# A change to a kernel

A Trainium2 kernel in Tile. Each change is traced through the code before it is run; then its result is given, and at the end why.

## The inputs

From the reference program:

~~~python
kernel_name = 'mk_gnn_resnorm_d1_gnn_r16_0762b3'
~~~

The reference program's inputs, by name, type and shape:

~~~text
x: float32 [512, 768]
src: int32 [16896]
dst: int32 [16896]
L0_gnn_W1: float32 [768, 6144]
L0_gnn_a_src1: float32 [8, 768]
L0_gnn_a_dst1: float32 [8, 768]
L0_gnn_b1: float32 [6144]
L0_gnn_W2: float32 [6144, 768]
L0_gnn_a_src2: float32 [1, 768]
L0_gnn_a_dst2: float32 [1, 768]
L0_gnn_b2: float32 [768]
~~~

## The kernel

This version passes the check below. Parts that the changes do not touch are left out, as marked.

~~~python
from contextlib import ExitStack
import concourse.bass as bass
import concourse.tile as tile
from concourse import mybir
from concourse._compat import with_exitstack
from concourse.masks import make_identity
F32 = mybir.dt.float32
F16 = mybir.dt.float16
BF16 = mybir.dt.bfloat16
I32 = mybir.dt.int32
U16 = mybir.dt.uint16
AF = mybir.ActivationFunctionType
ALU = mybir.AluOpType
AX = mybir.AxisListType
NEG_SLOPE = 0.2
EPS_DEN = 1e-16
EPS_LN = 1e-5
NO_EDGE = -1e30
TINY = 1e-18
def kernel_body(tc: tile.TileContext, *args):
    with ExitStack() as ctx:
        flags = ctx.enter_context(tc.tile_pool(name="flags", bufs=1))
        ctx.enter_context(tc.manual_schedule())
        flag = flags.tile([1, 1], I32, name="flag")
        again = gat_pass(tc, flag, *args)
        with tc.If(again != 0, label="again"):
            gat_pass(tc, None, *args)
# ... lines 28 to 44 left out
):
    nc = tc.nc
    P = 128
    N, D = x.shape
    H = a_src1.shape[0]
    E = src.shape[0]
    NT = N // P
    DC = D // P
    HALF = D // 2
    EC = E // P
    EH = EC // 2
    HK = DC // 2
    HN = N // 2
    SQ = 32
    L, R = slice(0, HALF), slice(HALF, D)
    assert N == NT * P and NT == 4 and D == DC * P and E == EC * P and EC == 2 * EH and EH <= P
    assert N <= 512 and HALF <= 512 and DC == 2 * HK
    const = ctx.enter_context(tc.tile_pool(name="const", bufs=1))
    keep = ctx.enter_context(tc.tile_pool(name="keep", bufs=1))
    wpool = ctx.enter_context(tc.tile_pool(name="weights", bufs=1))
    hpool = ctx.enter_context(tc.tile_pool(name="hpool", bufs=2))
    small = ctx.enter_context(tc.tile_pool(name="small", bufs=4))
    qpool = ctx.enter_context(tc.tile_pool(name="qpool", bufs=4))
    drows = ctx.enter_context(tc.tile_pool(name="drows", bufs=2, space=bass.MemoryType.DRAM))
    xdram = ctx.enter_context(tc.tile_pool(name="xdram", bufs=1, space=bass.MemoryType.DRAM))
    counting = ExitStack()
    ohp = counting.enter_context(tc.tile_pool(name="onehot", bufs=1))
    tr = ctx.enter_context(tc.tile_pool(name="tr", bufs=2, space=bass.MemoryType.PSUM))
    bc = ctx.enter_context(tc.tile_pool(name="bc", bufs=1, space=bass.MemoryType.PSUM))
    mm = counting.enter_context(tc.tile_pool(name="mm0", bufs=3, space=bass.MemoryType.PSUM))
    held = counting.enter_context(tc.tile_pool(name="held", bufs=2, space=bass.MemoryType.PSUM))
    def row_bcast(ap_row):
        return bass.AP(tensor=ap_row.tensor, offset=ap_row.offset, ap=[[0, P], [1, D]])
    idx_i = ohp.tile([EH, 2, 2, P], I32, name="idx_i")
    for j, v in enumerate((dst, src)):
        nc.sync.dma_start(idx_i[:, j], v.rearrange("(r c p) -> c r p", p=P, c=EH))
    def load_x():
        t_ = hpool.tile([P, NT, D], F32, name="hs")
        for t in range(NT):
            nc.sync.dma_start(t_[:, t, :], x[t * P:(t + 1) * P, :])
        return t_
    W1, W2, A = {}, {}, {}
    def load_w(W, h, slot, m):
        t1 = w1_halves[1] if slot == "w1" else wpool.tile([P, HK, HALF], F32, name=f"{slot}t1")
        upper = m[:HK * P, :].rearrange("(k p) d -> p k d", p=P)
        nc.sync.dma_start(t1, upper[:, :, L])
        nc.gpsimd.dma_start(t1, upper[:, :, R], accum_op=ALU.add)
        rows_ = w1_rows if slot == "w1" else wpool.tile([P, DC, D], F32, name=f"{slot}r")
# ... lines 93 to 95 left out
        def rest():
            nc.gpsimd.dma_start(W[h][0][:, :, R], m[HK * P:, R].rearrange("(k p) d -> p k d", p=P),
                                accum_op=ALU.add)
        return rest
    TH = 2 * P
    def third(rows_, k, n):
        return rows_[:, 2 * k:2 * k + 2, n * TH:(n + 1) * TH]
    def square(t_, j):
        return t_[:, j * 2 * TH:(j + 1) * 2 * TH].rearrange("p (k n) -> p k n", k=2)
    CHUNKS = {"w1": ((0, 3), (2, 5), (1, 4)), "w2": ((0, 1), (2, 3), (4, 5))}
    def add_up(o, i):
        nc.gpsimd.dma_start(o, i, accum_op=ALU.add)
    def thirds_of(m, slot, flat, rows_):
        chunks = CHUNKS[slot]
        def part(k, n):
            lo, hi = chunks[k]
            return m[lo * P:(hi + 1) * P, n * TH:(n + 1) * TH].rearrange("(k p) d -> p k d", p=P)[:, ::hi - lo]
        def load_rows(k):
            for j, c in enumerate(chunks[k]):
                nc.sync.dma_start(rows_[:, 2 * k + j, :], m[c * P:(c + 1) * P, :])
        def load_pairs():
            pair_ = flat(1)
            for j, (p, k0, k1, n) in enumerate((("P13", 0, 2, 2), ("P12", 0, 1, 0))):
                B_[p] = square(pair_, j)
                nc.sync.dma_start(B_[p], part(k0, n))
                add_up(B_[p], part(k1, n))
        def load_four(*names):
            four = flat(4)
            for j, p in enumerate(("P11", "P10")):
                B_[p] = square(four, j)
                if p in names:
                    nc.sync.dma_start(B_[p], part(0, 1))
            add_up(B_["P11"], part(1, 1))
        raw = {(k, n): third(rows_, k, n) for k in range(3) for n in range(3)}
        B_ = dict(P8=raw[0, 2], P9=raw[0, 0], P5=raw[0, 1], P14=raw[2, 1], P4=raw[2, 0], P0=raw[1, 2], P3=raw[2, 2],
                  P7=raw[1, 0], P1=raw[1, 1])
        def op(o, a, b, how):
            def do():
                if o in ("P6", "P2"):
                    B_[o] = square(flat(2), ("P6", "P2").index(o))
                nc.vector.tensor_tensor(B_[o], B_[a], B_[b], op=how)
            return do
# ... lines 138 to 141 left out
    def load_thirds(h):
        tiles = {}
        def flat(j):
            if j not in tiles:
                tiles[j] = wpool.tile([P, HK, HALF], F32, name=f"w2t{j}").rearrange("p k n -> p (k n)")
            return tiles[j]
        rows_ = wpool.tile([P, DC, D], F32, name="w2r")
# ... lines 149 to 156 left out
    def load_second(h):
        B_, part, load_rows, load_pairs, load_four, ops = thirds_of(w2[h * D:(h + 1) * D, :], "w1", w1_sums.get, w1_rows)
        def load_rest():
            load_rows(2)
            add_up(B_["P14"], part(0, 1))
            load_rows(1)
            add_up(B_["P1"], part(1, 2))
            add_up(B_["P0"], B_["P12"])
            load_four("P11", "P10")
            add_up(B_["P10"], B_["P1"])
        ops["P7"] = lambda: add_up(B_["P7"], B_["P6"])
        return B_, ops, load_pairs, lambda: load_rows(0), load_rest
    def load_w1(h, slot="w2"):
        return load_w(W1, h, slot, w1[:, h * D:(h + 1) * D])
    def load_w2(h, slot):
        return load_w(W2, h, slot, w2[h * D:(h + 1) * D, :])
    def load_a(h, a_s, a_d):
        A[h] = []
        for name, a in (("a_s", a_s), ("a_d", a_d)):
            v = wpool.tile([P, D], F32, name=name)
            nc.sync.dma_start(v, row_bcast(a))
            A[h].append(v)
    x_sb = hpool.tile([P, NT, D], F32, name="hs")
    w1_rows = wpool.tile([P, DC, D], F32, name="w1r")
    w1_halves = {j: wpool.tile([P, HK, HALF], F32, name=f"w1t{j}") for j in (1, 2, 4)}
    w1_sums = {j: t_.rearrange("p k n -> p (k n)") for j, t_ in w1_halves.items()}
    W1[0] = [w1_rows[:, :HK], w1_rows[:, HK:]]
    def block(m, r, cols):
        return m[r * HK * P:(r + 1) * HK * P, cols].rearrange("(k p) d -> p k d", p=P)
# ... lines 186 to 196 left out
    b1_rows = ohp.tile([H * DC, P], F32, name="b1_rows")
# ... lines 198 to 201 left out
    def sums_by_dma(W_, m, slot):
        lo_, hi_, t1_ = W_
        t2, t4 = (w1_halves[j] if slot == "w1" else wpool.tile([P, HK, HALF], F32, name=f"{slot}t{j}") for j in (2, 4))
        for t_, cols in ((t2, R), (t4, L)):
            nc.sync.dma_start(t_, block(m, 1, cols))
        additions = [lambda: nc.gpsimd.dma_start(t2, t1_, accum_op=ALU.add),
                     lambda: nc.gpsimd.dma_start(t4, t2, accum_op=ALU.add)]
        return dict(P1=lo_[:, :, L], P2=hi_[:, :, L], P3=hi_[:, :, R], P4=t4, P5=t1_, P6=t2,
                    P7=lo_[:, :, R]), additions
    B0, additions0 = sums_by_dma(W1[0], w1_0, "w1")
    load_a(0, a_src1[0], a_dst1[0])
    zeros = ohp.tile([P, 512], BF16, name="zeros")
    nc.vector.memset(zeros, 0.0)
    idle = bc.tile([P, 512], F32, name="bc")
    def keep_warm(n):
        for _ in range(n):
            nc.tensor.matmul(idle, zeros[:, :P], zeros, start=True, stop=True)
    keep_warm(7)
    nodes = ohp.tile([P, N], F16, name="nodes")
    nc.gpsimd.iota(nodes, pattern=[[1, N]], base=0, channel_multiplier=0,
                   allow_small_or_imprecise_dtypes=True)
    ident = const.tile([P, P], F32, name="ident")
    make_identity(nc, ident)
    eps_ln = const.tile([P, 1], F32, name="eps_ln")
    nc.vector.memset(eps_ln, EPS_LN)
    ones = const.tile([P, 1], F32, name="ones")
    nc.vector.memset(ones, 1.0)
    picks = const.tile([P, 2], F32, name="picks")
# ... lines 230 to 232 left out
    far = const.tile([P, 1], F32, name="far")
    nc.vector.memset(far, -NO_EDGE)
    tiny = const.tile([P, 1], F32, name="tiny")
    nc.vector.memset(tiny, TINY)
    wide = keep.tile([P, 2, SQ], F32, name="wide")
    nc.vector.memset(wide, 0.0)
    xT = keep.tile([P, DC, N], F32, name="xT")
    def turn_x(t, r):
        ps = mm.tile([P, 512], F32, name="mm")
        for k in range(HK):
            nc.tensor.transpose(ps[:, k * P:(k + 1) * P], x_sb[:, t, (r * HK + k) * P:(r * HK + k + 1) * P], ident)
        nc.scalar.copy(xT[:, r * HK:(r + 1) * HK, t * P:(t + 1) * P],
                       ps[:, :HALF].rearrange("p (k n) -> p k n", n=P))
    general = flag is None
    idx_f = ohp.tile([EH, 2, 2, P], F32, name="idx_f")
    if general:
        nc.vector.tensor_copy(idx_f, idx_i)
        idx = ohp.tile([P, 2, EC], F32, name="idx")
        psi = tr.tile([P, 512], F32, name="tr")
        for j in range(2):
            for r in range(2):
                nc.tensor.transpose(psi[:, (2 * j + r) * EH:(2 * j + r + 1) * EH], idx_f[:, j, r, :],
                                    ident[:EH, :EH])
        nc.vector.tensor_copy(idx, psi[:, :2 * EC].rearrange("p (j c) -> p j c", j=2))
    else:
        B = 32
        blocks = []
        for c in range(EC):
            m = (c + 0.5) * P * N / E
            b = int(m // B)
            slack = 2 + 16 * (m / N * (1 - m / N)) ** 0.5
            lo, hi = b - (m - b * B < slack), b + ((b + 1) * B - m < slack)
            blocks.append(range(max(lo, 0), min(hi, N // B - 1) + 1))
        assert max(map(len, blocks)) <= 2
        QC = EC // NT
        QW = QC + QC % 2
        base = ohp.tile([P, 2, EC], F32, name="base")
        rel = ohp.tile([P, 2, NT, QW], F16, name="rel")
        for k in range(2):
            firsts = [b[k] if k < len(b) else None for b in blocks]
            lo = 0
            while lo < EC:
                hi = lo + 1
                while hi < EC and firsts[hi] == firsts[lo]:
                    hi += 1
                nc.gpsimd.memset(base[:, k, lo:hi], float(2 * N if firsts[lo] is None else firsts[lo] * B))
                lo = hi
        if QW > QC:
            nc.gpsimd.memset(rel[:, :, :, QC:], -1.0)
        offsets = ohp.tile([P, B, 2, QW], F16, name="offsets")
        nc.vector.tensor_copy(offsets.rearrange("p b k c -> p b (k c)"),
                              nodes[:, :B].unsqueeze(2).to_broadcast([P, B, 2 * QW]))
        nc.vector.tensor_copy(idx_f, idx_i)
        turn_x(0, 0)
        turn_x(1, 0)
        psi = tr.tile([P, 512], F32, name="tr")
        for j in range(2):
            for r in range(2):
                nc.tensor.transpose(psi[:, j * EC + r * EH:j * EC + (r + 1) * EH], idx_f[:, j, r, :], ident[:EH, :EH])
        nc.vector.tensor_tensor(rel[:, :, :, :QC],
                                psi[:, :EC].rearrange("p (q c) -> p q c", c=QC).unsqueeze(1).to_broadcast([P, 2, NT, QC]),
                                base.rearrange("p k (q c) -> p k q c", c=QC), op=ALU.subtract)
        idx = ohp.tile([P, EC], F32, name="idx")
        nc.vector.tensor_copy(idx, psi[:, EC:2 * EC])
    cnt = keep.tile([P, NT, N], F32, name="cnt")
    absent = keep.tile([P, NT, N], BF16, name="absent")
    xS = keep.tile([P, 3, HK, HN], F32, name="xS")
    scr = keep.tile([P, D], BF16, name="scr")
    V = keep.tile([P, DC, 2], F32, name="V")
    V2 = keep.tile([P, DC], F32, name="V2")
    al2 = keep.tile([P, 2, NT], F32, name="al2")
    own2 = keep.tile([P, NT], F32, name="own2")
    def left(aT, s):
        a11, a12 = aT[:, :HK, :HN], aT[:, HK:, :HN]
        a21, a22 = aT[:, :HK, HN:], aT[:, HK:, HN:]
        tt = nc.vector.tensor_tensor
        return dict(P1=a11, P2=a12, P3=s[:, 2], P4=a22, P5=s[:, 0], P6=s[:, 1], P7=a21), [
            lambda: tt(s[:, 0], a21, a22, op=ALU.subtract),
            lambda: tt(s[:, 1], s[:, 0], a11, op=ALU.subtract),
            lambda: tt(a21, a11, a21, op=ALU.subtract),
            lambda: tt(s[:, 2], a12, s[:, 1], op=ALU.add),
        ]
    def right(W_, slot):
        lo, hi, t1 = W_
        b11, t3, b21, b22 = lo[:, :, L], lo[:, :, R], hi[:, :, L], hi[:, :, R]
        t2, t4 = (w1_halves[j] if slot == "w1" else wpool.tile([P, HK, HALF], F32, name=f"{slot}t{j}") for j in (2, 4))
        tt = nc.vector.tensor_tensor
        return dict(P1=b11, P2=b21, P3=b22, P4=t4, P5=t1, P6=t2, P7=t3), [
            lambda: tt(t2, t1, b22, op=ALU.add),
            lambda: tt(t4, t2, b21, op=ALU.add),
        ]
    def product(ps, A_, B_, p, i, start, between=None):
        for k in range(HK):
            if between and k == HK - 1:
                between()
            nc.tensor.matmul(ps[:, :HALF], A_[p][:, k, i * P:(i + 1) * P], B_[p][:, k, :],
                             start=start and k == 0, stop=k == HK - 1, skip_group_check=True)
    HS, AL, BC = {}, {}, {}
    def new_alpha(h):
        AL[h] = (wide[:, h % 2, :NT], small.tile([P, NT], F32, name="al_d"))
    def half_logits(h, t):
        return [lambda al=al, a=a, sign=sign: nc.vector.scalar_tensor_tensor(
            scr, HS[h][:, t, :], sign, a, op0=ALU.mult, op1=ALU.mult, accum_out=al[:, t:t + 1])
            for al, a, sign in zip(AL[h], A[h], (1.0, -1.0))]
    def logits(h, feats, t):
        for al, a, sign in zip(AL[h], A[h], (1.0, -1.0)):
            nc.vector.scalar_tensor_tensor(scr, feats[:, t, :], sign, a, op0=ALU.mult,
                                           op1=ALU.mult, accum_out=al[:, t:t + 1])
    def projection(h, XA, B_):
        HS[h] = hpool.tile([P, NT, D], F32, name="hs")
        new_alpha(h)
        return by_halves(HS[h], XA, B_)
    def by_halves(hs, XA, B_):
        bank = {}
        tt = nc.vector.tensor_tensor
        def pair(p, i, start, empty):
            def multiply():
                if start:
                    bank[i] = mm.tile([P, 512], F32, name="mm")
                product(bank[i], XA, B_, p, i, start)
            return multiply, lambda: empty(i, bank[i][:, :HALF])
        steps = [
            ("P1", True, lambda i, ps: nc.scalar.copy(hs[:, 2 + i, L], ps)),
            ("P2", False, lambda i, ps: nc.scalar.copy(hs[:, i, L], ps)),
            ("P6", True, lambda i, ps: tt(hs[:, i, R], hs[:, 2 + i, L], ps, op=ALU.add)),
            ("P7", True, lambda i, ps: tt(hs[:, 2 + i, R], hs[:, i, R], ps, op=ALU.add)),
            ("P4", False, lambda i, ps: tt(hs[:, 2 + i, L], hs[:, i, R], ps, op=ALU.add)),
# ... lines 360 to 363 left out
    STEPS = dict(P8=("a", (1, 2), 1.0), P13=("x", (1, 2), -1.0), P9=("b", (1, 0), 1.0), P2=("y", (0, 0), 1.0),
# ... lines 365 to 367 left out
    def by_thirds(dest, A_, B_, order, fresh, by_dma=()):
        bank, begun, free = {}, set(), list(passed)
        def out(o):
            return dest[:, 2 * o[0]:2 * o[0] + 2, o[1] * TH:(o[1] + 1) * TH]
        def step(p):
# ... lines 373 to 375 left out
            def multiply(between=None):
                first = chain not in bank
                if first:
                    bank[chain] = mm.tile([P, 512], F32, name="mm")
                for i in range(2):
                    for k in range(2):
                        if between and i == k == 1:
                            between()
                        nc.tensor.matmul(bank[chain][:, i * TH:(i + 1) * TH], A_[p][:, k, i * P:(i + 1) * P], B_[p][:, k, :],
                                         start=first and i == k == 0, stop=k == 1, skip_group_check=True)
            def empty():
                ps = bank[chain].rearrange("p (i n) -> p i n", i=2)
                if copied:
                    nc.scalar.activation(out(o), ps, AF.Copy, scale=sign)
                elif p in by_dma:
                    free.append(free.pop(0))
                    part = free[-1].rearrange("p (i n) -> p i n", i=2)
                    nc.scalar.activation(part, ps, AF.Copy, scale=sign)
                    nc.gpsimd.dma_start(out(o), part, accum_op=ALU.add)
                else:
                    nc.vector.tensor_tensor(out(o), out(o), ps, op=ALU.add if sign > 0 else ALU.subtract)
            return multiply, empty
        return [step(p) for p in order]
    def project_by_thirds(h, A_, B_):
        HS[h] = hpool.tile([P, NT, D], F32, name="hs")
        new_alpha(h)
        return by_thirds(HS[h], A_, B_, ("P8", "P13", "P9", "P2", "P4", "P12", "P6", "P0", "P1", "P10", "P5", "P14", "P11", "P7", "P3"),
                         True)
    def second_by_thirds(h, A_, B_):
        return by_thirds(h2, A_, B_, ("P13", "P2", "P8", "P4", "P12", "P9", "P6", "P0", "P1", "P14", "P10", "P5", "P11", "P7", "P3"),
                         False, ("P13", "P2", "P8", "P0", "P7", "P3") if h + 2 < H else ("P13", "P2", "P8", "P0"))
    def second(A_, B_):
        bank = {}
        def pair(p, i, start, acc, new):
            def multiply(between=None):
                if start:
                    bank[i] = mm.tile([P, 512], F32, name="mm")
                product(bank[i], A_, B_, p, i, start, between)
            def empty():
                a, ps = acc(i), bank[i][:, :HALF]
                if new:
                    nc.scalar.copy(a, ps)
                else:
                    nc.vector.tensor_tensor(a, a, ps, op=ALU.subtract if p == "P7" else ALU.add)
            return multiply, empty
        steps = [
            ("P1", True, lambda i: u2[:, i, :], True),
            ("P2", False, lambda i: h2[:, i, L], False),
# ... lines 424 to 428 left out
        ]
        return [pair(p, i, *rest) for p, *rest in steps for i in range(2)]
    def weight_sums():
        nc.vector.tensor_tensor(W1[0][2], W1[0][0][:, :, L], W1[0][0][:, :, R], op=ALU.add)
        additions0[0]()
        nc.gpsimd.dma_start(W1[0][0][:, :, R], block(w1_0, 1, R), accum_op=ALU.add)
        additions0[1]()
        load_w1(1, "w2")()
        B_, additions1 = sums_by_dma(W1[1], w1[:, D:2 * D], "w2")
        for f in additions1:
            f()
        return B_
    b1T = const.tile([P, H * DC], F32, name="b1T")
    nb1T = const.tile([P, H * DC], F32, name="nb1T")
    def counted(t, ps):
        nc.scalar.copy(cnt[:, t, :], ps[:, :N])
        nc.scalar.activation(absent[:, t, :], ps[:, :N], AF.Relu, bias=far, scale=NO_EDGE)
    deferred = []
    def counted_by_steps(t, ps):
        steps = ohp.tile([P, N + 1], F32, name="steps")
        nc.scalar.activation(steps[:, 1:], ps[:, :N], AF.Copy, scale=0.5)
        nc.scalar.activation(steps[:, :1], ps[:, N - 1:N], AF.Copy, scale=-0.5)
        nc.vector.tensor_tensor(cnt[:, t, :], steps[:, 1:], steps[:, :N], op=ALU.subtract)
        deferred.append(lambda: nc.scalar.activation(absent[:, t, :], cnt[:, t, :], AF.Relu, bias=far, scale=NO_EDGE))
    def first_projection(h, XA, B_, between):
        HS[h] = hs = hpool.tile([P, NT, D], F32, name="hs")
        new_alpha(h)
        bank = {}
        def step(p, over, i, out, op):
            def multiply():
                if over is None:
                    bank[p, i] = (held if p == "P1" else mm).tile([P, 512], F32, name="held" if p == "P1" else "mm")
                else:
                    bank[p, i] = bank[over, i]
                product(bank[p, i], XA, B_, p, i, over is None)
            def empty():
                ps, o = bank[p, i][:, :HALF], out(i)
                if op is None:
                    nc.scalar.copy(o, ps)
                else:
                    nc.vector.tensor_tensor(o, o, ps, op=op)
            return multiply, empty, op is not None
        steps = [
            ("P1", None, lambda i: hs[:, i, L], None),
            ("P2", None, lambda i: hs[:, i, L], ALU.add),
            ("P5", None, lambda i: hs[:, 2 + i, R], None),
            ("P3", "P5", lambda i: hs[:, i, R], None),
            ("P6", "P1", lambda i: hs[:, i, R], ALU.subtract),
            ("P7", "P1", lambda i: hs[:, 2 + i, R], ALU.subtract),
            ("P4", "P1", lambda i: hs[:, 2 + i, L], None),
        ]
        def firsts():
            for k in range(HK):
                if k == HK - 1:
                    between()
                for i in range(2):
                    if k == 0:
                        bank["P1", i] = held.tile([P, 512], F32, name="held")
                    nc.tensor.matmul(bank["P1", i][:, :HALF], XA["P1"][:, k, i * P:(i + 1) * P], B_["P1"][:, k, :],
                                     start=k == 0, stop=k == HK - 1, skip_group_check=True)
        items = [step(p, over, i, out, op) for p, over, out, op in steps for i in range(2)]
        for i, multiply in enumerate((firsts, lambda: None)):
            items[i] = (multiply, *items[i][1:])
        return items
    def spread(h):
        BC[h] = tr.tile([P, 512], F32, name="tr")
        for t in range(NT):
            nc.tensor.transpose(BC[h][:, t * P:(t + 1) * P],
                                AL[h][0][:, t:t + 1].to_broadcast([P, P]), ident)
    def row_out(h):
        turned = small.tile([P, SQ], F32, name="turned", bufs=1)
        nc.vector.transpose(turned, wide[:, h % 2, :])
        row = drows.tile([NT, P], F32, name="drow")
        for j in range(P // SQ):
            nc.sync.dma_start(row[:, j * SQ:(j + 1) * SQ], turned[j * SQ:j * SQ + NT, :])
        BC[h] = qpool.tile([P, N], F32, name="q")
        r = row[:, :]
        nc.sync.dma_start(BC[h], bass.AP(tensor=r.tensor, offset=r.offset, ap=[[0, P], [1, N]]))
    def lift(h, t):
        q = BC[h] if 0 < h < H and t + 1 == NT else qpool.tile([P, N], F32, name="q")
        nc.scalar.activation(q, BC[h][:, :N], AF.Identity, bias=AL[h][1][:, t:t + 1], scale=-1.0)
        return q
    def leak(q):
        nc.vector.scalar_tensor_tensor(q, q, NEG_SLOPE, q, op0=ALU.mult, op1=ALU.min)
    def rank(q, t):
        nmax = small.tile([P, 1], F32, name="nmax")
        nc.vector.tensor_tensor_reduce(out=q, in0=q, in1=(cnt if folded else absent)[:, t, :], scale=1.0,
                                       scalar=-NO_EDGE / 2 if folded else -NO_EDGE, op0=ALU.add, op1=ALU.min, accum_out=nmax)
        if folded:
            dens[t] = small.tile([P, 1], F32, name="den")
            nc.scalar.activation(q, q, AF.Exp, bias=nmax, scale=-1.0, accum_out=dens[t])
        else:
            nc.scalar.activation(q, q, AF.Exp, bias=nmax, scale=-1.0)
        return q
    folded, dens = [], {}
    def logarithm(tiles):
        nc.scalar.activation(cnt[:, tiles, :], cnt[:, tiles, :], AF.Ln, bias=tiny)
        folded.append(True)
    def fold_count(t):
        nc.vector.tensor_tensor(cnt[:, t, :], absent[:, t, :], cnt[:, t, :], op=ALU.subtract)
    def turn_b1():
        psb = mm.tile([P, 512], F32, name="mm")
        nc.tensor.transpose(psb[:, :H * DC], b1_rows, ident[:H * DC, :H * DC])
        nc.scalar.copy(b1T, psb[:, :H * DC])
        nc.scalar.activation(nb1T, psb[:, :H * DC], AF.Copy, scale=-1.0)
    XA, xsums = left(xT, xS)
    def rest_of_x():
        if not general:
            for t in range(2):
                turn_x(t, 1)
    items = first_projection(0, XA, B0, rest_of_x)
    again = None
    if not general:
        S = 2
        order = {False: [], True: []}
        for g in range(NT):
            rs = [[c for c in range(EC) if int((c + 0.5) * P * N / E) // B == b] for b in range(g * 4, g * 4 + 4)]
            while any(rs):
                order[g == S] += [r.pop(0) for r in rs if r]
        hits = {}
        for b in (b for bs in blocks for b in bs):
            hits[b] = hits.get(b, 0) + 1
        todo = dict(hits)
        cps, done = {}, set()
        od = ohp.tile([P, B, 2, NT, QW], BF16, name="odw", bufs=1)
        def destinations(q_):
            nc.vector.tensor_tensor(od[:, :, :, q_, :], rel[:, :, q_, :].unsqueeze(1).to_broadcast([P, B, 2, QW]),
                                    offsets, op=ALU.is_equal)
        def inside():
            below = ohp.tile([P, 2, NT, QW], F16, name="below")
            nc.vector.tensor_scalar(below, rel, float(B), None, op0=ALU.is_lt)
            nc.vector.scalar_tensor_tensor(below, rel, 0.0, below, op0=ALU.is_ge, op1=ALU.mult, accum_out=found)
        nidx = ohp.tile([P, EC], F32, name="nidx")
        def by_steps(b):
            return b * B // P == S
        hot = {}
        def one_hot(c, steps):
            hot[c, steps] = o = ohp.tile([P, N], BF16, name="os", bufs=32)
            if steps:
                nc.scalar.activation(o, nodes, AF.Sign, bias=nidx[:, c:c + 1])
            else:
                nc.vector.tensor_scalar(o, nodes, idx[:, c:c + 1], None, op0=ALU.is_equal)
        def kinds(batch, steps):
            return [c for c in batch if any(by_steps(b) == steps for b in blocks[c])]
        def sources(chunks, between):
            for j, c in enumerate(chunks):
                if j == len(chunks) // 2:
                    for f in between:
                        f()
                one_hot(c, False)
        queues = [[] for _ in range(0, P, B)]
        def count(batch, rest):
            for c, b in ((c, b) for c in batch for b in blocks[c]):
                queues[b * B % P // B].append((c, b, hot[c, by_steps(b)]))
            while any(queues) and (rest or all(queues) or sum(map(len, queues)) > 3):
                for c, b, h_ in [q_.pop(0) for q_ in queues if q_]:
                    t, r = b * B // P, b * B % P
                    if t not in cps:
                        pool, name = (bc, "bc") if t == S else (tr, "tr")
                        cps[t] = pool.tile([P, 512], F32, name=name)
                    nc.tensor.matmul(cps[t][r:r + B, :N], od[:, :, b - blocks[c][0], c // QC, c % QC], h_,
                                     start=todo[b] == hits[b], stop=todo[b] == 1,
                                     tile_position=(0, r), skip_group_check=True)
                    todo[b] -= 1
            for t in range(NT):
                if t not in done and all(todo[b] == 0 for b in range(t * P // B, (t + 1) * P // B)):
                    (counted_by_steps if t == S else counted)(t, cps[t])
                    done.add(t)
        turns = {3: [(2, 0), (3, 0), (2, 1), (3, 1)]}
        keep_warm(1)
        found = const.tile([P, 1], F32, name="found")
        wholes = len(items)
        s1, s2, s3, s4 = xsums
        def ask():
            nc.vector.tensor_scalar(flag, pst[:1, :1], -1.0, float(E), op0=ALU.mult, op1=ALU.add)
        extra = {0: [inside], 1: [lambda: B1.update(weight_sums()), ask, s1, s2, s4], 3: [s3],
                 5: [lambda: logits(0, HS[0], 0)],
# ... lines 606 to 609 left out
        for ours, theirs in ((16, 0), (8, 8), (8, 8), (12, 4), (12, 4), (12, 4), (13, 3), (14, 2), (4, 0)):
            take = [order[k][:m] for k, m in ((False, ours), (True, theirs))]
            del order[False][:ours], order[True][:theirs]
            batches.append(take[0][:ours // 2] + take[1] + take[0][ours // 2:])
        assert not any(order.values())
        pos, made, quarter, waiting = 0, set(), EC // NT, []
        for n, batch in enumerate(batches):
            for k in sorted({c // quarter for c in batch} - made):
                destinations(k)
                made.add(k)
            if n + 1 < len(batches):
                sources(kinds(batch, False), waiting)
            if n + 2 == len(batches):
                sources(kinds(batches[-1], False), [])
            ahead = kinds(batches[n + 1], True) if n + 1 < len(batches) else []
            items_here = max(wants[n] - pos if n < len(wants) else 0, 1)
            share = len(ahead) // (items_here + 1) if n == 0 else -(-len(ahead) // items_here)
            waiting = []
            for f in extra.pop(n, []):
                f()
            while n < len(wants) and pos < wants[n]:
                if pos == wholes:
                    pairs = projection(1, XA, B1)
                    items += [(m, e, False) for m, e in pairs[:4]]
                multiply, empty, on_vector = items[pos]
                multiply()
                if on_vector:
                    waiting.append(empty)
                else:
                    empty()
                pos += 1
                for t, r in turns.get(pos, []):
                    turn_x(t, r)
                if pos == 1:
                    nc.scalar.activation(nidx, idx, AF.Copy, bias=0.5, scale=-1.0)
                part = 0 if n == 0 and pos == 2 else share
                for c in ahead[:part]:
                    one_hot(c, True)
                del ahead[:part]
            for c in ahead:
                one_hot(c, True)
            if n == 2:
                turn_b1()
            if n + 1 == len(batches):
                spread(0)
                q = [lift(0, t) for t in range(2)]
                for f in deferred:
                    f()
                q += [lift(0, t) for t in range(2, NT)]
# ... lines 659 to 662 left out
            if n == 0:
                pst = mm.tile([P, 512], F32, name="mm")
                nc.tensor.matmul(pst[:1, :1], found, ones, start=True, stop=True)
            if n == 3:
                again = nc.values_load(flag[:1, :1], min_val=0, max_val=E)
            count(batch, n + 1 == len(batches))
        assert not extra and not waiting and pos == len(items) and len(done) == NT
    else:
        for t in range(NT):
            ps = mm.tile([P, 512], F32, name="mm")
            for c in range(EC):
                o1 = ohp.tile([P, P], BF16, name="od", bufs=4)
                o2 = ohp.tile([P, N], BF16, name="os", bufs=32)
                nc.vector.tensor_scalar(o1, nodes[:, t * P:(t + 1) * P], idx[:, 0, c:c + 1], None,
                                        op0=ALU.is_equal)
                nc.vector.tensor_scalar(o2, nodes, idx[:, 1, c:c + 1], None, op0=ALU.is_equal)
                nc.tensor.matmul(ps[:, :N], o1, o2, start=c == 0, stop=c == EC - 1)
            counted(t, ps)
            for r in range(2):
                turn_x(t, r)
# ... lines 683 to 686 left out
        for m, e, _ in items:
# ... lines 688 to 702 left out
    mm = ctx.enter_context(tc.tile_pool(name="mm", bufs=5, space=bass.MemoryType.PSUM))
    late = ctx.enter_context(tc.tile_pool(name="late", bufs=1))
    h2 = late.tile([P, NT, D], F32, name="h2")
    pass_ = late.tile([P, 2, 2 * TH], F32, name="pass")
# ... lines 707 to 709 left out
    gT = late.tile([P, DC, N], F32, name="gT")
    gS = late.tile([P, 3, HK, HN], F32, name="gS")
    PT = late.tile([P, NT, N], F32, name="PT")
    pS = late.tile([P, 3, 2, HN], F32, name="pS")
    work = ctx.enter_context(tc.tile_pool(name="work", bufs=2))
    def weigh(q, t, scale=True):
        if folded:
            den = dens.pop(t)
        else:
            den = small.tile([P, 1], F32, name="den")
            nc.vector.scalar_tensor_tensor(q, q, 1.0, cnt[:, t, :], op0=ALU.mult, op1=ALU.mult,
                                           accum_out=den)
        rden = small.tile([P, 1], F32, name="rden")
# ... lines 723 to 727 left out
    def turn(q, t):
        ps = tr.tile([P, 512], F32, name="tr")
        for s in range(NT):
            nc.tensor.transpose(ps[:, s * P:(s + 1) * P], q[:, s * P:(s + 1) * P], ident)
        nc.scalar.copy(PT[:, :, t * P:(t + 1) * P], ps[:, :N].rearrange("p (s d) -> p s d", d=P))
    parted = {}
    def turn_out(q, t, rden=None):
        if rden is not None:
            nc.scalar.activation(q, q, AF.Copy, scale=rden)
        apart = pS[:, t].rearrange("p k n -> p (k n)") if t < 3 else work.tile([P, N], F32, name="nr")
        apart = apart.bitcast(U16)
        nc.scalar.copy(apart.rearrange("p (h n) -> p h n", h=2), q.bitcast(U16).rearrange("p (n h) -> p h n", h=2))
        parted[t] = work.tile([P, N], F32, name="zr", bufs=3).bitcast(U16)
        nc.sync.dma_start(parted[t].rearrange("p (j d) -> p j d", d=P), apart, transpose=True)
    def turn_in(t):
        nc.scalar.copy(PT.rearrange("p s n -> p (s n)").bitcast(U16).rearrange("p (s n h) -> p s n h", s=NT, h=2)[
            :, :, t * P:(t + 1) * P, :], parted.pop(t).rearrange("p (h s d) -> p s d h", h=2, s=NT))
    def elu(h, c, z, cols, name, spare=None):
        j = h * DC + c
        n = z.shape[-1]
        neg = work.tile([P, n], F32, name=f"n{name}")
        pos = work.tile([P, n], F32, name=f"z{name}", bufs=3 if name == "r" else 2) if spare is None else spare
        nc.scalar.activation(neg, z, AF.Relu, bias=nb1T[:, j:j + 1], scale=-1.0)
        nc.scalar.activation(pos, z, AF.Relu, bias=b1T[:, j:j + 1])
        nc.scalar.activation(neg, neg, AF.Exp, scale=-1.0)
        return lambda: nc.vector.scalar_tensor_tensor(gT[:, c, cols], neg, -1.0, pos, op0=ALU.add, op1=ALU.add)
# ... lines 754 to 768 left out
    def right_sums():
        b11, b12, b21, b22 = PT[:, :2, near], PT[:, :2, far_], PT[:, 2:, near], PT[:, 2:, far_]
        t1, t2, t4 = pS[:, 0], pS[:, 1], pS[:, 2]
        tt = nc.vector.tensor_tensor
        return dict(P1=b11, P2=b21, P3=b22, P4=t4, P5=t1, P6=t2, P7=b12), [
            lambda: tt(t1, b11, b12, op=ALU.add),
            lambda: tt(t2, t1, b22, op=ALU.add),
            lambda: tt(b12, b12, b22, op=ALU.add),
            lambda: tt(t4, t2, b21, op=ALU.add),
        ]
    def mixed(h, A_, B_, fill, ends=()):
        tt = nc.vector.tensor_tensor
        behind = []
        def some(c, j):
            for f in fill[c][j]:
                f()
        for c in range(HK):
            u = work.tile([P, HN], F32, name="u")
            w = work.tile([P, HN], F32, name="w")
            zr = work.tile([P, N], F32, name="zr", bufs=3)
            bank = {}
            def part(p, over=None):
                if over is None:
                    bank[p] = mm.tile([P, 512], F32, name="mm")
                else:
                    bank[p] = bank[over]
                for k in range(2):
                    nc.tensor.matmul(bank[p][:, :HN], A_[p][:, k, c * P:(c + 1) * P], B_[p][:, k, :],
                                     start=over is None and k == 0, stop=k == 1, skip_group_check=True)
                return bank[p][:, :HN]
# ... lines 799 to 816 left out
            def others(c=c, u=u, zr=zr):
                return [elu(h, HK + c, zr, slice(0, N), "r", spare=zr), elu(h, c, u, far_, "l", spare=u)]
            behind = [others]
        return behind[0]()
    def near_first(h, A_, B_, sums, fill):
        tt = nc.vector.tensor_tensor
        banks, us, nears = {}, {}, {}
        def part(c, p, over=None):
            if over is None:
                banks[c, p] = mm.tile([P, 512], F32, name="mm")
            else:
                banks[c, p] = banks[c, over]
            for k in range(2):
                nc.tensor.matmul(banks[c, p][:, :HN], A_[p][:, k, c * P:(c + 1) * P], B_[p][:, k, :],
                                 start=over is None and k == 0, stop=k == 1, skip_group_check=True)
            return banks[c, p][:, :HN]
        def begin(c):
            us[c] = work.tile([P, HN], F32, name="u")
            nc.scalar.copy(us[c], part(c, "P1"))
        def near_half(c):
            nears[c] = elu(h, c, part(c, "P2", "P1"), near, "l")
        def some(c, j):
            for f in fill.get((c, j), ()):
                f()
# ... lines 841 to 847 left out
        for c in range(HK):
            if c == 2:
                begin(c)
            u, w, zr = us[c], work.tile([P, HN], F32, name="w"), work.tile([P, N], F32, name="zr", bufs=3)
# ... lines 852 to 870 left out
            def others(c=c, u=u, zr=zr):
                return [elu(h, HK + c, zr, slice(0, N), "r", spare=zr), elu(h, c, u, far_, "l", spare=u)]
# ... lines 873 to 876 left out
    RELOAD = 5
    stored = xdram.tile([P, RELOAD * 2 * TH], F32, name="xd")
    def x_thirds():
        a = {(i, k): xT[:, 2 * k:2 * k + 2, i * TH:(i + 1) * TH] for i in range(2) for k in range(3)}
        X = dict(P2=a[0, 0], P4=a[1, 2], P0=a[1, 1], P8=a[0, 2], P13=a[0, 1], P9=a[1, 0])
        X.update({p: square(gF, j) for j, p in enumerate(("P7", "P1", "P3", "P14", "P11"))})
        X.update({p: square(xF[:, lo:], 0) for lo, p in ((0, "P10"), (D, "P6"), (D + 2 * TH, "P12"), (D + 4 * TH, "P5"))})
        def op(o, u, v, how):
            return lambda: nc.vector.tensor_tensor(o, u, v, op=how)
        def negative(o, u, v):
            return lambda: nc.vector.scalar_tensor_tensor(o, u, -1.0, v, op0=ALU.mult, op1=ALU.subtract)
        plus, minus = ALU.add, ALU.subtract
# ... lines 889 to 896 left out
    def reload_x():
        nc.sync.dma_start(gF[:, :RELOAD * 2 * TH], stored)
# ... lines 899 to 901 left out
    def give(t):
        turn_out(q[t], t, weigh(q[t], t, scale=False))
# ... lines 904 to 916 left out
    def g_thirds(h):
# ... lines 918 to 920 left out
        G = dict(P2=a[0, 0], P4=a[1, 2], P0=a[1, 1])
# ... lines 922 to 924 left out
        def op(o, u, v, how):
            return lambda: nc.vector.tensor_tensor(G[o], u, v, op=how)
        def negative(o, u, v):
            return lambda: nc.vector.scalar_tensor_tensor(G[o], u, -1.0, v, op0=ALU.mult, op1=ALU.subtract)
        plus, minus = ALU.add, ALU.subtract
# ... lines 930 to 935 left out
    def attended(k):
        b1_, b2_ = (wpool.tile([P, HK, HALF], F32, name=f"w2t{j}").rearrange("p k n -> p (k n)") for j in (2, 4))
        nc.sync.dma_start(b1_[:, :D], w2[(H - 1) * D + k * P:(H - 1) * D + (k + 1) * P, :])
        nc.sync.dma_start(b2_[:, :D], row_bcast(a_src2[0]))
        for b, cols in ((b2_, L), (b1_, R)):
            nc.sync.dma_start(b[:, D:], row_bcast(a_dst2[0])[:, cols])
        def times(cols, a, sign, out):
            return lambda: nc.vector.scalar_tensor_tensor(
                scr[:, cols], b1_[:, cols], sign, a, op0=ALU.mult, op1=ALU.mult, accum_out=out[:, k:k + 1])
        return [times(slice(0, D), b2_[:, :D], 1.0, V[:, :, 0]), times(L, b2_[:, D:], -1.0, V[:, :, 1]),
                times(R, b1_[:, D:], -1.0, V2)]
    behind, in_second, in_third = [], [], {}
    attend = []
    def score(t):
        q[t] = lift(h + 1, t)
    def scored(t):
        leak(q[t])
        rank(q[t], t)
    def out_by_dma(t):
        turn_out(q[t], t, weigh(q[t], t, scale=False))
    def scale(t):
        nc.scalar.activation(q[t], q[t], AF.Copy, scale=weigh(q[t], t, scale=False))
    for h in range(H - 1):
# ... lines 959 to 962 left out
        elif h:
            A[H] = []
            for j, a in ((2, a_src2[0]), (4, a_dst2[0])):
                v = wpool.tile([P, HK, HALF], F32, name=f"w2t{j}").rearrange("p k n -> p (k n)")[:, :D]
# ... lines 967 to 1029 left out
            def of_b(*names):
                return [sums2.pop(p) for p in names if p in sums2]
# ... lines 1032 to 1039 left out
            def sum_up(*names):
                return [gsums[p] for p in names]
            def at(f, *args):
                return [lambda: f(*args)]
# ... lines 1044 to 1059 left out
            def also(n, *what):
                plan[n] = plan.get(n, []) + list(what)
# ... lines 1062 to 1156 left out
    parts = [(h2[:, 2 + i, L], i, ALU.add) for i in range(2)] + [
        (h2[:, j + i, R], i, ALU.subtract) for j in (2, 0) for i in range(2)]
    def fold(parts):
        for part, i, op in parts:
            nc.vector.tensor_tensor(part, part, u2[:, i, :], op=op)
    rows = tr.tile([P, 512], F32, name="tr")
    def add_rows(lhsT, rhs, j, cols, start, stop):
        nc.tensor.matmul(rows[32 * j:32 * j + 2, cols], lhsT, rhs, start=start, stop=stop,
                         tile_position=(0, 32 * j), skip_group_check=True)
    def given(t):
        return [lambda al=al, a=a, sign=sign: nc.vector.scalar_tensor_tensor(
            scr, h2[:, t, :], sign, a, op0=ALU.mult, op1=ALU.mult, accum_out=al[:, t:t + 1])
            for al, a, sign in zip(AL[H], A[H], (1.0, -1.0))]
# ... lines 1170 to 1174 left out
    def run(*fs):
        for f in fs:
            f()
# ... lines 1178 to 1187 left out
    row2 = work.tile([P, N], F32, name="nr")
    nc.scalar.copy(row2, rows[:, :N])
    fold(parts[:2])
    own = tr.tile([P, 512], F32, name="tr")
    def pick():
        BC[H] = bc.tile([P, 512], F32, name="bc")
        nc.tensor.matmul(BC[H][:, :N], picks[:, 0:1].to_broadcast([P, P]), row2, start=True, stop=True)
        for t in range(NT):
            nc.tensor.matmul(own[:, t:t + 1], row2[:, t * P:(t + 1) * P], picks[:, 1:2], start=True, stop=True)
# ... lines 1197 to 1200 left out
    def weighed(t):
        rden[t] = weigh(q[t], t, scale=False)
        turn_out(q[t], t)
# ... lines 1204 to 1227 left out
    if not general:
        tc.mark_branch_hint_location("again", "LikelyTaken", [mybir.EngineType.Activation, mybir.EngineType.DVE, mybir.EngineType.SP])
    def bias(t):
        nc.vector.tensor_tensor(xr[:, t, :], xr[:, t, :], b2_bc, op=ALU.add)
    bias(0)
    y = hpool.tile([P, NT, D], F32, name="hs")
    for t in range(NT):
        edges = (0, HALF, D) if t + 1 < NT else (0, HALF, HALF + 2 * P, D)
        parts = [slice(a, b) for a, b in zip(edges, edges[1:])]
        st = small.tile([P, len(parts), nc.vector.BN_STATS_DIM], F32, name=f"st{len(parts)}")
        for g, cols in enumerate(parts):
            ps = mm.tile([P, 512], F32, name="mm")
# ... lines 1240 to 1249 left out
        mv = small.tile([P, nc.vector.BN_AGGR_DIM], F32, name="mv")
        nc.vector.bn_aggr(mv, st)
        rstd = small.tile([P, 1], F32, name="rstd")
# ... lines 1253 to 1255 left out
        if t + 1 == NT:
            ours = L
            off = small.tile([P, 1], F32, name="off")
# ... lines 1259 to 1264 left out
_INS = ['x', 'src', 'dst', 'L0_gnn_W1', 'L0_gnn_a_src1', 'L0_gnn_a_dst1', 'L0_gnn_b1',
        'L0_gnn_W2', 'L0_gnn_a_src2', 'L0_gnn_a_dst2', 'L0_gnn_b2']
_OUTS = [((512, 768), 'float32')]
def kernel(**inputs):
# ... lines 1269 to 1275 left out
    for name in _INS:
        a = _np.ascontiguousarray(inputs[name])
        arrays[f"in_{name}_dram"] = a
        args.append(nc.dram_tensor(f"in_{name}_dram", a.shape, _mybir.dt.from_np(a.dtype), kind="ExternalInput").ap())
    for i, (shape, dtype) in enumerate(_OUTS):
        dt = _mybir.dt.from_np(_np.dtype(dtype))
        args.append(nc.dram_tensor(f"out_{i}_dram", shape, dt, kind="ExternalOutput").ap())
# ... lines 1283 to 1288 left out
~~~

## The check

Each version is built for the chip and then run in the instruction-level simulator with its race detector on. The run must end, and the outputs must be finite and agree with the reference within bounds. A version can fail by a data race, a semaphore race, a deadlock, NaN or inf, wrong values, a read of memory that it has not written, or a refusal by the build. The simulator fills memory that was never written with NaN and refuses most reads of bytes that still belong to an earlier tile. Tile gives a tile its slot at its first write; tiles of one tag take their slots in the order in which the code first writes them, while other ready work may be reordered; a deadlock over slots is found when the kernel is built.

## Change 1, to the kernel above

~~~diff
--- before.py
+++ after.py
@@ -17,6 +17,8 @@
 EPS_LN = 1e-5
 NO_EDGE = -1e30
 TINY = 1e-18
+DIGIT = 4096.0
+ROUND = 1.5 * 2 ** 23 * DIGIT
 def kernel_body(tc: tile.TileContext, *args):
     with ExitStack() as ctx:
         flags = ctx.enter_context(tc.tile_pool(name="flags", bufs=1))
@@ -294,6 +296,13 @@
                                 base.rearrange("p k (q c) -> p k q c", c=QC), op=ALU.subtract)
         idx = ohp.tile([P, EC], F32, name="idx")
         nc.vector.tensor_copy(idx, psi[:, EC:2 * EC])
+        digits = ohp.tile([P, 2, EC], F32, name="digits")
+        minus = ohp.tile([P, 2, EC], F32, name="minus")
+        fold = ohp.tile([P, EC], F32, name="fold")
+        nc.gpsimd.tensor_scalar(fold, idx, float(HN), -float(HN), op0=ALU.is_ge, op1=ALU.mult)
+        nc.gpsimd.tensor_tensor(digits[:, 0], fold, idx, op=ALU.add)
+        nc.gpsimd.tensor_scalar(digits[:, 1], fold, -(DIGIT - 1) / HN, 1.0, op0=ALU.mult, op1=ALU.add)
+        nc.gpsimd.tensor_scalar(minus, digits, -1.0, None, op0=ALU.mult)
     cnt = keep.tile([P, NT, N], F32, name="cnt")
     absent = keep.tile([P, NT, N], BF16, name="absent")
     xS = keep.tile([P, 3, HK, HN], F32, name="xS")
@@ -444,11 +453,11 @@
         nc.scalar.copy(cnt[:, t, :], ps[:, :N])
         nc.scalar.activation(absent[:, t, :], ps[:, :N], AF.Relu, bias=far, scale=NO_EDGE)
     deferred = []
-    def counted_by_steps(t, ps):
-        steps = ohp.tile([P, N + 1], F32, name="steps")
-        nc.scalar.activation(steps[:, 1:], ps[:, :N], AF.Copy, scale=0.5)
-        nc.scalar.activation(steps[:, :1], ps[:, N - 1:N], AF.Copy, scale=-0.5)
-        nc.vector.tensor_tensor(cnt[:, t, :], steps[:, 1:], steps[:, :N], op=ALU.subtract)
+    def counted_in_digits(t, ps):
+        upper = ohp.tile([P, HN], F32, name="upper", bufs=2)
+        nc.vector.tensor_scalar(upper, ps[:, :HN], ROUND, ROUND, op0=ALU.add, op1=ALU.subtract)
+        nc.vector.tensor_tensor(cnt[:, t, :HN], ps[:, :HN], upper, op=ALU.subtract)
+        nc.scalar.activation(cnt[:, t, HN:], upper, AF.Copy, scale=1.0 / DIGIT)
         deferred.append(lambda: nc.scalar.activation(absent[:, t, :], cnt[:, t, :], AF.Relu, bias=far, scale=NO_EDGE))
     def first_projection(h, XA, B_, between):
         HS[h] = hs = hpool.tile([P, NT, D], F32, name="hs")
@@ -549,6 +558,7 @@
         for b in (b for bs in blocks for b in bs):
             hits[b] = hits.get(b, 0) + 1
         todo = dict(hits)
+        assert max(hits.values()) * P < DIGIT / 2 and (DIGIT + 1) * max(hits.values()) * P < 2 ** 24
         cps, done = {}, set()
         od = ohp.tile([P, B, 2, NT, QW], BF16, name="odw", bufs=1)
         def destinations(q_):
@@ -558,18 +568,18 @@
             below = ohp.tile([P, 2, NT, QW], F16, name="below")
             nc.vector.tensor_scalar(below, rel, float(B), None, op0=ALU.is_lt)
             nc.vector.scalar_tensor_tensor(below, rel, 0.0, below, op0=ALU.is_ge, op1=ALU.mult, accum_out=found)
-        nidx = ohp.tile([P, EC], F32, name="nidx")
-        def by_steps(b):
-            return b * B // P == S
+        by_scalar = set(order[True])
         hot = {}
-        def one_hot(c, steps):
-            hot[c, steps] = o = ohp.tile([P, N], BF16, name="os", bufs=32)
-            if steps:
-                nc.scalar.activation(o, nodes, AF.Sign, bias=nidx[:, c:c + 1])
+        def one_hot(c, _):
+            hot[c] = o = ohp.tile([P, HN], BF16, name="os", bufs=56)
+            if c in by_scalar:
+                nc.scalar.activation(o, nodes[:, :HN], AF.Square, bias=minus[:, 0, c:c + 1])
+                nc.scalar.activation(o, o, AF.Relu, bias=digits[:, 1, c:c + 1], scale=minus[:, 1, c:c + 1])
             else:
-                nc.vector.tensor_scalar(o, nodes, idx[:, c:c + 1], None, op0=ALU.is_equal)
-        def kinds(batch, steps):
-            return [c for c in batch if any(by_steps(b) == steps for b in blocks[c])]
+                nc.vector.tensor_scalar(o, nodes[:, :HN], digits[:, 0, c:c + 1], digits[:, 1, c:c + 1],
+                                        op0=ALU.is_equal, op1=ALU.mult)
+        def kinds(batch, scalar):
+            return [c for c in batch if (c in by_scalar) == scalar]
         def sources(chunks, between):
             for j, c in enumerate(chunks):
                 if j == len(chunks) // 2:
@@ -579,20 +589,20 @@
         queues = [[] for _ in range(0, P, B)]
         def count(batch, rest):
             for c, b in ((c, b) for c in batch for b in blocks[c]):
-                queues[b * B % P // B].append((c, b, hot[c, by_steps(b)]))
+                queues[b * B % P // B].append((c, b, hot[c]))
             while any(queues) and (rest or all(queues) or sum(map(len, queues)) > 3):
                 for c, b, h_ in [q_.pop(0) for q_ in queues if q_]:
                     t, r = b * B // P, b * B % P
                     if t not in cps:
                         pool, name = (bc, "bc") if t == S else (tr, "tr")
                         cps[t] = pool.tile([P, 512], F32, name=name)
-                    nc.tensor.matmul(cps[t][r:r + B, :N], od[:, :, b - blocks[c][0], c // QC, c % QC], h_,
+                    nc.tensor.matmul(cps[t][r:r + B, :HN], od[:, :, b - blocks[c][0], c // QC, c % QC], h_,
                                      start=todo[b] == hits[b], stop=todo[b] == 1,
                                      tile_position=(0, r), skip_group_check=True)
                     todo[b] -= 1
             for t in range(NT):
                 if t not in done and all(todo[b] == 0 for b in range(t * P // B, (t + 1) * P // B)):
-                    (counted_by_steps if t == S else counted)(t, cps[t])
+                    counted_in_digits(t, cps[t])
                     done.add(t)
         turns = {3: [(2, 0), (3, 0), (2, 1), (3, 1)]}
         keep_warm(1)
@@ -640,8 +650,6 @@
                 pos += 1
                 for t, r in turns.get(pos, []):
                     turn_x(t, r)
-                if pos == 1:
-                    nc.scalar.activation(nidx, idx, AF.Copy, bias=0.5, scale=-1.0)
                 part = 0 if n == 0 and pos == 2 else share
                 for c in ahead[:part]:
                     one_hot(c, True)
~~~

### Trace

1. The diff, in order.
 - Constants: `DIGIT = 4096.0`, `ROUND = 1.5 * 2**23 * 4096`.
 - After `idx`: new `ohp` tiles `digits`, `minus` ([P, 2, EC]) and `fold` ([P, EC]), filled by four GpSimd ops.
 - `counted_by_steps` becomes `counted_in_digits`: tag `upper` (bufs 2), writes to `cnt`, and an append to `deferred`.
 - An assert on `hits`.
 - `nidx` and `by_steps` go and `by_scalar` comes. `one_hot` makes [P, HN] tiles, tag `os`, bufs 56, keyed by `c`.
 - `count` writes `cps[t][r:r+B, :HN]` and calls `counted_in_digits` for every t, where t != S used `counted` before.
 - The `nidx` activation at `pos == 1` goes.

2. Sizes. The batch list takes ours = 16+8+8+12+12+12+13+14+4 = 99 and theirs = 33, and `assert not any(order.values())` holds in the passing code. So EC = 132, EH = 66, QC = 33, N = 512, HN = 256. Batch sizes are eight of 16, then 4.

3. Digits. `fold` is -256 where idx >= 256, else 0. `digits[:, 0]` is idx or idx-256. `digits[:, 1]` = fold * (-4095/256) + 1, which is 4096 or 1, exact because 4095/256 is dyadic. All operands are SBUF F32, none in PSUM, which GpSimd cannot access, and of `fold` and `digits` each core reads only partitions it wrote. `idx` is written by `tensor_copy(idx, psi[:, EC:2*EC])` just before.

4. Are the one-hots exact? Vector: is_equal, then times 1 or 4096; both are exact in BF16. The two pointer scalars share F32. Scalar: Square(node - d0) is 0 on a match and at least 1 elsewhere, and 1 stays 1 in BF16. Relu(d1 - d1*sq) then gives d1 or 0. With sq = 65025 the value is negative, so 0. `minus` is a local name; the printed `plus, minus = ...` lines sit inside `x_thirds` and `g_thirds` and bind their own locals. The later `def fold` rebinds the name after the tile's last use.

5. The assert: m per chunk is 512/132 = 3.88. Slack peaks at 10, so a middle block collects about (32+20)/3.88 = 13.4, at most 14 chunks. 14*128 = 1792 < 2048, and 4097*1792 = 7.3e6 < 2^24. It holds.

6. Does the rounding split the digits? At 1.5*2^35 the fp32 step is 2^12. Adding and subtracting ROUND leaves the nearest multiple of 4096, and the low digit is below 2048, so this is exact in the Vector engine's FP32 compute. `cnt[:, t, :HN]` gets the remainder and `cnt[:, t, HN:]` gets upper/4096. All 512 columns are written. The output is F32 in SBUF, with one PSUM input per instruction, which is legal.

7. PSUM. Each quadrant r holds one block b of tile t, and its first matmul has `start`. Only columns :HN are written, and only :HN are read. Pools and names for `cps` are unchanged.

8. Slots of `os`. Live at once are the present batch (16), scalar ones ahead (at most 8), and leftovers (at most 3, from `sum(...) > 3`). Late in the loop, batch 7 plus the last 4 give 20 and leftovers. 56 suffices. Bytes: 56*512 = 28672 against 32*1024 = 32768. Removed: steps 2052, nidx 528. Added: 1056+1056+528+2048. The net is less space.

9. Does every `hot[c]` exist? `by_scalar` is taken from the full `order[True]`, before the deletions. Batch 0 has theirs = 0, so all 16 come from `sources` at n = 0. Scalar chunks of batch n+1 are made as `ahead` at n. Batch 8's four are made at n = 7 under `n + 2 == len(batches)`. None is missing.

10. Who writes `absent`, and when? Before, `counted` wrote it at once for t = 0, 1, 3, and only t = 2 went through `deferred`. Now all four go through `deferred.append(lambda: ...)`. The printed consumer is inside the loop:
 `if n + 1 == len(batches): spread(0) ... for f in deferred: f()`
 and `count(batch, n + 1 == len(batches))` follows it at the end of the same iteration. Is any tile completed only by that last count?

11. `order[False]` lists g = 0, then 1, then 3, 33 chunks each. Running totals of ours are 16, 24, 32, 44, 56, 68, 81, 95, 99. Chunks of g = 3 begin at position 66, inside batch 5, and positions 95 to 98, batch 8, are all g = 3. Their home blocks are 12 to 15, which is t = 3. `todo` counts every hit, so some `todo[b]` with b in 12..15 stays above 0 until the count at n = 8.
 - First trips: t = 0 needs its g = 0 chunks and neighbours and is done in the early batches; its closure is in the list.
 - Middle: t = 1 ends once g = 1 and the boundary chunks of g = 2 are counted. t = 2 was already required to be in the list by n = 8, and its chunks end at batch 7.
 - Last: at n = 8 the loop over `deferred` runs first. Then `count(batch, True)` drains the queues and calls `counted_in_digits(3, cps[3])`, which appends a closure after the iteration has ended.
 No printed line runs the list again.

12. Is `absent[:, 3, :]` read? `rank` uses `(cnt if folded else absent)[:, t, :]`, so either it reads `absent` directly, or `folded` is set and `fold_count(t)` computes `absent[:, t, :] - cnt[:, t, :]`. The calls for head 0 lie in left-out lines, but every head's `q[t]` for t = 3 needs one or the other. `absent` is a `keep` tile with no other printed writer than `counted` (now general path only) and this closure. A second run of the list in the left-out lines would have repeated tile 2's activation in the old code; nothing printed suggests it.

13. Remaining places. `found`, `ask` and `flag` are untouched. Dropping the `nidx` activation removes a producer with no printed reader left. Both ScalarE passes write `o`, the second in place, and are tracked by the tile. The general branch's own `os` tiles with bufs 32 live in another call's pool.

14. Weighing. Arithmetic, slots, PSUM regions and space close. The one open place is certain on every schedule, being Python call order: the activation producing `absent[:, 3, :]` is never issued, and the mask for the last node tile is read from bytes nobody wrote. That memory holds NaN, so NaN would follow through `tensor_tensor_reduce` and Exp. The read of never-written memory is met first. The forecast is a failure by an unwritten read, with NaN as the nearest alternative label.

Verdict before the run: it reads memory that it has not written, or goes out of bounds (chance of passing: 12 in 100).

### Result

The version read memory that it had not written, or went out of bounds.

~~~text
RuntimeError: Attempt to read data for sbuf tensor absent_240 (id: 35) accessed memory that's uninitialized
~~~

## Trying a fix

Steps 10 to 12 found this: the message's `absent_240` is the `absent` tile, whose third node slice loses its writer. A repair must issue that activation after the last drain; issuing it at once for every `t` but `S` restores the old order and leaves tile 2 deferred.

~~~diff
--- before.py
+++ after.py
@@ -459,5 +459,10 @@
         nc.vector.tensor_tensor(cnt[:, t, :HN], ps[:, :HN], upper, op=ALU.subtract)
         nc.scalar.activation(cnt[:, t, HN:], upper, AF.Copy, scale=1.0 / DIGIT)
-        deferred.append(lambda: nc.scalar.activation(absent[:, t, :], cnt[:, t, :], AF.Relu, bias=far, scale=NO_EDGE))
+        def mask():
+            nc.scalar.activation(absent[:, t, :], cnt[:, t, :], AF.Relu, bias=far, scale=NO_EDGE)
+        if t == S:
+            deferred.append(mask)
+        else:
+            mask()
     def first_projection(h, XA, B_, between):
         HS[h] = hs = hpool.tile([P, NT, D], F32, name="hs")
~~~

Tiles 0, 1 and 3 get their mask as soon as both halves of `cnt` are issued, so the last `count` also writes `absent[:, 3, :]`. Tile 2 keeps its place, with an unchanged batch order. `S` is bound before any call. No tile or slot is added. The remaining risk is a fault in the digit arithmetic or in left-out lines that the failed read hid; the exact sums make that less likely. Chance of passing: 88 in 100.

The patched version passed the check.

The pass confirms that issuing the mask at once for every `t` but `S` cures the fault, and that no second fault lay behind it in the simulator; the patched version was not run on a chip. The cause's "third node slice" is the slice of index 3, the fourth. The patch adds no extra order and gives up only the postponing of tiles 0, 1 and 3.

## Why change 1 failed

A postponed call takes effect only if its append comes before the list is last run; this is Python call order, read from the code. In the starting kernel `counted` wrote `absent` at once for t = 0, 1 and 3, and only t = 2, complete before the last batch, used the list.

On a chip (not run) the mask would be whatever bytes SBUF held, so edges of the last tile would be masked by garbage; that is harm.

The trace in hindsight. The forecast was right, and steps 10 to 12 decided it.

Recounted: 99 + 33 chunks, totals 81, 95, 99, 33 chunks per group, at most 14 hits, 14*128 = 1792, 4097*1792 = 7341824, 4688 bytes added against 6676 removed.

Step 2 states EC = 132 more firmly than its reason allows, as the slices and the assert alone give at most 132. Step 12 rests on left-out lines for the reader, for the calls of head 0 and for the absence of a second run of the list. The message settles that an unwritten part was read, but names no slice; the printed call order singles out index 3, and the pass after a patch that issues the masks of tiles 0, 1 and 3 at once agrees with it. That pass also supports the closed doubts on digits, slots and PSUM, in the simulator only.

To carry over. When a change routes more cases through a list of postponed calls, find where the list is last run and check, for each case including the last, that its append comes before that point in program order.
